# A change to a kernel

A Trainium2 kernel in Tile. Each change is traced through the code before it is run; then its result is given, and at the end why.

## The inputs

From the reference program:

~~~python
kernel_name = 'mk_gnn_resnorm_d1_gnn_r8_6c7342'
_drawn_inputs = setup_inputs
def setup_inputs(seed: int=0):
    np.random.seed(seed)
    _w = jnp.asarray
    def _rec_inputs():
        import jax
        import jax.numpy as jnp
        _gk = jax.random.key(seed)
        x = -0.0005121 + 1.001 * jax.random.normal(jax.random.fold_in(_gk, 1), (12500, 64), jnp.float32)
        _s = jax.random.randint(jax.random.fold_in(_gk, 2), (100000,), 0, 12500, jnp.int32)
        _d = jax.random.randint(jax.random.fold_in(_gk, 3), (100000,), 0, 12500, jnp.int32)
        _loop = jnp.arange(12500, dtype=jnp.int32)
        src = jnp.concatenate([_s, _d, _loop])
        dst = jnp.concatenate([_d, _s, _loop])
        _o = jnp.argsort(dst, stable=True)
        src = src[_o]
        dst = dst[_o]
        edge_attr_32 = 0.000216709 + 1.00012 * jax.random.normal(jax.random.fold_in(_gk, 12), (212500, 32), jnp.float32)
        return (x, src, dst, edge_attr_32)
    x, src, dst, edge_attr_32 = _rec_inputs()
    def _L0_gnn_setup():
        import jax, jax.numpy as jnp
        import numpy as np
        N_NODES = 6250
        N_EDGES = 100000
        D_NODE = 64
        D_EDGE = 32
        D_HID = 128
        def _mlp(x, W1, b1, W2, b2):
            return jax.nn.relu(x @ W1 + b1) @ W2 + b2
        key = jax.random.key(seed)
        ks = jax.random.split(key, 12)
        inp = {'nodes': jax.random.normal(ks[0], (N_NODES, D_NODE), dtype=jnp.float32), 'row': jax.random.randint(ks[1], (N_EDGES,), 0, N_NODES, dtype=jnp.int32), 'col': jax.random.randint(ks[2], (N_EDGES,), 0, N_NODES, dtype=jnp.int32), 'edge_features': jax.random.normal(ks[3], (N_EDGES, D_EDGE), dtype=jnp.float32)}
        d_in_msg = 2 * D_NODE + D_EDGE
        inp['mW1'] = jax.random.normal(ks[4], (d_in_msg, D_HID), dtype=jnp.float32) / np.sqrt(d_in_msg)
        inp['mb1'] = jnp.zeros((D_HID,), dtype=jnp.float32)
        inp['mW2'] = jax.random.normal(ks[5], (D_HID, D_NODE), dtype=jnp.float32) / np.sqrt(D_HID)
        inp['mb2'] = jnp.zeros((D_NODE,), dtype=jnp.float32)
        d_in_upd = 2 * D_NODE
        inp['uW1'] = jax.random.normal(ks[6], (d_in_upd, D_HID), dtype=jnp.float32) / np.sqrt(d_in_upd)
        inp['ub1'] = jnp.zeros((D_HID,), dtype=jnp.float32)
        inp['uW2'] = jax.random.normal(ks[7], (D_HID, D_NODE), dtype=jnp.float32) / np.sqrt(D_HID)
        inp['ub2'] = jnp.zeros((D_NODE,), dtype=jnp.float32)
        return inp
    _L0_gnn_all = _L0_gnn_setup()
    _L0_gnn_in = {k: v for k, v in _L0_gnn_all.items() if k in ('mW1', 'mb1', 'mW2', 'mb2', 'uW1', 'ub1', 'uW2', 'ub2')}
    del _L0_gnn_all
    return {'x': x, 'src': src, 'dst': dst, 'edge_attr_32': edge_attr_32, 'L0_gnn_mW1': _L0_gnn_in['mW1'], 'L0_gnn_mb1': _L0_gnn_in['mb1'], 'L0_gnn_mW2': _L0_gnn_in['mW2'], 'L0_gnn_mb2': _L0_gnn_in['mb2'], 'L0_gnn_uW1': _L0_gnn_in['uW1'], 'L0_gnn_ub1': _L0_gnn_in['ub1'], 'L0_gnn_uW2': _L0_gnn_in['uW2'], 'L0_gnn_ub2': _L0_gnn_in['ub2']}
def setup_inputs(seed=0):
    import zlib
    import numpy as np
    out = dict(_drawn_inputs(seed))
    spreads = {'L0_gnn_mb1': (0.0, 0.1),
     'L0_gnn_mb2': (0.0, 0.1),
     'L0_gnn_ub1': (0.0, 0.437),
     'L0_gnn_ub2': (0.0, 0.358)}
    factors = {}
    for name, (base, spread) in spreads.items():
        noise = np.random.default_rng([zlib.crc32(name.encode()), seed]).standard_normal(out[name].shape)
        drawn = base * np.exp(spread * noise) if base else spread * noise
        out[name] = jnp.asarray(drawn.astype(out[name].dtype))
    for name, factor in factors.items():
        out[name] = (out[name] * factor).astype(out[name].dtype)
    return out
~~~

## The kernel

This version passes the check below. Parts that the changes do not touch are left out, as marked.

~~~python
from contextlib import ExitStack
import numpy as np
import concourse.bass as bass
import concourse.tile as tile
from concourse import mybir
from concourse.masks import make_identity
from concourse._compat import with_exitstack
F32 = mybir.dt.float32
BF16 = mybir.dt.bfloat16
I32 = mybir.dt.int32
AF = mybir.ActivationFunctionType
ALU = mybir.AluOpType
ET = mybir.EngineType
PSUM = bass.MemoryType.PSUM
DRAM = bass.MemoryType.DRAM
P = 128
N = 12500
E = 212500
D = 64
DE = 32
H = 128
EPS = 1e-5
W = 32
# ... lines 24 to 55 stand in the diff
@with_exitstack
def ordered(ctx: ExitStack, tc: tile.TileContext, a, ok):
    nc = tc.nc
    x, out = a["x"], a["out"]
    const = ctx.enter_context(tc.tile_pool(name="const", bufs=1))
# ... lines 61 to 157 stand in the diff
    nc.scalar.dma_start(b2, a["mb2"][:, None])
    u1s = const.tile([D, H], F32, name="u1s")
    nc.scalar.dma_start(u1s, a["uW1"][D:, :])
    ux = const.tile([D + 1, H], F32, name="ux")
    nc.scalar.dma_start(ux[1 : D + 1, :], a["uW1"][:D, :])
    ub1 = const.tile([H, 1], F32, name="ub1")
# ... lines 164 to 172 stand in the diff
    wc = const.tile([H, H], F32, name="wc")
# ... lines 174 to 225 stand in the diff
        return t, c, sum(tiles_of(g))
    def window(g):
        if g >= G:
            return
        if g % SB == 0:
            n = min(SB, G - g)
            _, v = nc.values_load_multi_w_load_instructions(
                start_i[0:1, g : g + n], engines=[ET.SP, ET.DVE], min_val=0, max_val=N - 1,
                skip_runtime_bounds_check_because="they were clamped to the nodes on the chip",
# ... lines 235 to 253 stand in the diff
        pre = prp.tile([P, TG, H], F32, name="pre")
# ... lines 255 to 282 stand in the diff
        nc.vector.tensor_tensor(agg[:, at], sg[:, :W], agg[:, at], ALU.add)
        nc.vector.tensor_tensor(xc[0:1, at], sg[0:1, W:], xc[0:1, at], ALU.add)
    def update(base, p, n):
        rows, q = slice(base, base + p * n), p * n
        def load():
            xin = up.tile([P, 4, D], F32, name="xin")
            nc.sync.dma_start(xin[:p, :n], x[rows, :].rearrange("(p n) d -> p n d", p=p))
            return xin
        def first(xin):
            u_ps = ups.tile([H, CH], F32, name="u_ps")
            nc.tensor.matmul(u_ps[:, :q], wc, agg[:, rows], start=True, stop=False)
# ... lines 294 to 307 stand in the diff
            mv = up.tile([P, 4, nc.vector.BN_AGGR_DIM], F32, name="mv")
            for k in range(n):
                nc.vector.bn_stats(stats[:p, k], y[:p, k])
                nc.vector.bn_aggr(mv[:p, k], stats[:p, k])
            rstd = up.tile([P, 4], F32, name="rstd")
            nc.scalar.activation(rstd[:p, :n], mv[:p, :n, 1], AF.Sqrt, bias=eps[:p])
            return y, mv, rstd
        def third(ymr):
            y, mv, rstd = ymr
            nc.vector.reciprocal(rstd[:p, :n], rstd[:p, :n])
            o = up.tile([P, 4, D], F32, name="o")
            for k in range(n):
                nc.vector.tensor_scalar(
                    o[:p, k], y[:p, k], mv[:p, k, 0:1], rstd[:p, k : k + 1],
                    ALU.subtract, ALU.mult,
# ... lines 323 to 329 stand in the diff
        if not now and waiting and waiting[0][0] <= g:
            steps = waiting.pop(0)[1]
            now = [steps[0](), *steps[1:]]
        elif now:
            got = now[1](now[0])
# ... lines 335 to 352 stand in the diff
            step_update(g - 2)
            add(g - 2, sg)
    while now or waiting:
        step_update(G)
R = 4
FULL = E // (P * R)
TAIL = E - FULL * R * P
LOAD = 8
NEAR = 3
ROWS = (N + P + P - 1) // P * P
SUMS = H + 1
CHUNKS = [(c * P * R, P, R) for c in range(N // (P * R))]
REST = N - len(CHUNKS) * P * R
CHUNKS.append((N - REST, REST // 2, 2))
assert REST % 2 == 0 and REST // 2 <= P and 0 < TAIL < P
@with_exitstack
def unordered(ctx: ExitStack, tc: tile.TileContext, a):
    nc = tc.nc
    x, out, src, dst = a["x"], a["out"], a["src"], a["dst_cols"]
    mW1, mb1, uW1 = a["mW1"], a["mb1"], a["uW1"]
    const = ctx.enter_context(tc.tile_pool(name="zconst", bufs=1))
    dram = ctx.enter_context(tc.tile_pool(name="zdram", bufs=1, space=DRAM))
    NF = FULL * R
    src_sb = const.tile([P, NF + 1], I32, name="zsrc_sb")
    nc.sync.dma_start(src_sb, src)
    dst_sb = const.tile([P, NF + 1], I32, name="zdst_sb")
    nc.scalar.dma_start(dst_sb, dst[:, : NF + 1])
    w1ab = const.tile([D + 1, 2, H], F32, name="w1ab")
    nc.sync.dma_start(w1ab[:D], mW1[0 : 2 * D, :].rearrange("(s k) h -> k s h", s=2))
    nc.vector.memset(w1ab[D : D + 1, 0, :], 0.0)
    nc.sync.dma_start(w1ab[D : D + 1, 1, :], mb1[None, :])
    w1c = const.tile([DE, H], F32, name="w1c")
    nc.sync.dma_start(w1c, mW1[2 * D :, :])
    w2 = const.tile([H, D], F32, name="w2")
    nc.sync.dma_start(w2, a["mW2"])
    b2 = const.tile([1, D], F32, name="zb2")
    nc.sync.dma_start(b2, a["mb2"][None, :])
    u1 = const.tile([D, 2, H], F32, name="u1")
    nc.sync.dma_start(u1, uW1.rearrange("(s k) h -> k s h", s=2))
    u1b = const.tile([H, 1], F32, name="u1b")
    nc.sync.dma_start(u1b, a["ub1"][:, None])
    u2 = const.tile([H, D], F32, name="zu2")
    nc.sync.dma_start(u2, a["uW2"])
    u2b = const.tile([1, D], F32, name="zu2b")
    nc.sync.dma_start(u2b, a["ub2"][None, :])
    xT_sb = const.tile([D + 1, N], F32, name="xT_sb")
    nc.vector.memset(xT_sb[D : D + 1, :], 1.0)
    nc.scalar.dma_start(xT_sb[:D, :], a["xT"])
    ident = const.tile([P, P], F32, name="zident")
    make_identity(nc, ident)
    ones = const.tile([P, P], F32, name="zones")
    nc.vector.memset(ones, 1.0)
    eps = const.tile([P, 1], F32, name="zeps")
    nc.vector.memset(eps, EPS)
    before = const.tile([P, P], F32, name="before")
    nc.gpsimd.affine_select(
        before, ones, pattern=[[-1, P]], base=0, channel_multiplier=1,
        compare_op=ALU.is_gt, fill=0.0,
    )
    spare = const.tile([P, 1], F32, name="spare")
    nc.gpsimd.iota(spare, pattern=[[0, 1]], base=N, channel_multiplier=1,
                   allow_small_or_imprecise_dtypes=True)
    dst_f = const.tile([P, NF + 1], F32, name="zdst_f")
    away = const.tile([P, NF + 1], F32, name="away")
    nc.vector.tensor_copy(dst_f, dst_sb)
    nc.vector.tensor_scalar(away, dst_f, -1.0, spare, ALU.mult, ALU.add)
    tables = [dram.tile([ROWS, SUMS], F32, name=f"sums{r}") for r in range(R)]
    per = ROWS // P
    part = per // 3
    assert part * 3 == per
    with tc.tile_pool(name="zero", bufs=1) as zp:
        zero = zp.tile([P, part * SUMS], F32, name="zzero")
        nc.vector.memset(zero, 0.0)
        for t in tables:
            flat = t.rearrange("(p a) w -> p (a w)", p=P)
            for k in range(3):
                nc.sync.dma_start(flat[:, k * part * SUMS : (k + 1) * part * SUMS], zero)
    by_src = dram.tile([N, H], F32, name="by_src")
    by_dst = dram.tile([N, H], F32, name="zby_dst")
    with tc.tile_pool(name="nodes", bufs=3) as np_, tc.tile_pool(
        name="znodes_ps", bufs=2, space=PSUM
    ) as nps:
        for base, p, n in CHUNKS:
            s = np_.tile([P, R, H], F32, name="za")
            d = np_.tile([P, R, H], F32, name="zb")
            ps = nps.tile([P, R, 2, H], F32, name="zps")
            for k in range(n):
                nc.tensor.matmul(
                    ps[:p, k].rearrange("p s h -> p (s h)"), xT_sb[:, base + k : base + p * n : n],
                    w1ab.rearrange("k s h -> k (s h)"), start=True, stop=True,
                )
            nc.vector.tensor_copy(s[:p, :n], ps[:p, :n, 0, :])
            nc.scalar.activation(d[:p, :n], ps[:p, :n, 1, :], AF.Copy)
            rows = slice(base, base + p * n)
            nc.sync.dma_start(by_src[rows, :].rearrange("(p n) h -> p n h", p=p), s[:p, :n])
            nc.scalar.dma_start(by_dst[rows, :].rearrange("(p n) h -> p n h", p=p), d[:p, :n])
    with tc.tile_pool(name="zef", bufs=3) as efp, tc.tile_pool(
        name="zgather", bufs=NEAR + 2
    ) as gp, tc.tile_pool(name="zedge", bufs=3) as ep, tc.tile_pool(
        name="zedge_ps", bufs=2, space=PSUM
    ) as eps_:
        ef_tiles = {}
        gathered = {}
        span = LOAD * R * P
        def load(b):
            c0, c1 = b * span, min(E, (b + 1) * span)
            if c0 < c1:
                t = efp.tile([DE, span], F32, name="ef_t")
                nc.sync.dma_start(t[:, : c1 - c0], a["efT"][:, c0:c1])
# ... lines 462 to 464 left out
        def gather(g):
            m, p = tiles(g)
            s = gp.tile([P, R, H], F32, name="zs")
            d = gp.tile([P, R, H], F32, name="zd")
            for j in range(m):
                t = g * R + j
                for o, table, idx in ((s, by_src, src_sb), (d, by_dst, dst_sb)):
                    nc.gpsimd.indirect_dma_start(
                        out=o[:p, j, :], out_offset=None, in_=table[:, :],
                        in_offset=bass.IndirectOffsetOnAxis(ap=idx[:p, t : t + 1], axis=0),
                    )
            gathered[g] = s, d
        def edges(g):
            m, p = tiles(g)
            t0 = g * R
            row = eps_.tile([P, R, P], F32, name="row")
            same = ep.tile([P, R, P], F32, name="same")
            sums = ep.tile([P, R, SUMS], F32, name="sums")
            earlier = ep.tile([P, R], F32, name="earlier")
            unused = ep.tile([P, P], F32, name="unused")
            rows_to = ep.tile([P, R], I32, name="rows_to")
            go = ep.tile([P, R], F32, name="go")
            for j in range(m):
                nc.tensor.transpose(
                    row[:p, j, :p], dst_f[:p, t0 + j : t0 + j + 1].to_broadcast([p, p]),
                    ident[:p, :p],
                )
            for j in range(m):
                col = dst_f[:p, t0 + j : t0 + j + 1]
                nc.vector.scalar_tensor_tensor(
                    same[:p, j, :p], row[:p, j, :p], col, ones[:p, :p],
                    op0=ALU.is_equal, op1=ALU.mult, accum_out=sums[:p, j, H:SUMS],
                )
                nc.vector.scalar_tensor_tensor(
                    unused[:p, :p], row[:p, j, :p], col, before[:p, :p],
                    op0=ALU.is_equal, op1=ALU.mult, accum_out=earlier[:p, j : j + 1],
                )
            nc.vector.scalar_tensor_tensor(
                go[:p, :m], earlier[:p, :m], 0.0, away[:p, t0 : t0 + m],
                op0=ALU.is_gt, op1=ALU.mult,
            )
            nc.vector.tensor_tensor(rows_to[:p, :m], go[:p, :m], dst_f[:p, t0 : t0 + m], ALU.add)
# ... lines 507 to 511 left out
            s, d = gathered.pop(g)
            pre = ep.tile([P, R, H], F32, name="zpre")
            nc.vector.tensor_tensor(pre[:p, :m], hp[:p, :m], s[:p, :m], ALU.add)
            nc.vector.tensor_tensor(pre[:p, :m], pre[:p, :m], d[:p, :m], ALU.add)
            h = ep.tile([P, R, H], F32, name="zh")
            nc.scalar.activation(h[:p, :m], pre[:p, :m], AF.Relu)
# ... lines 518 to 520 left out
            nc.scalar.activation(sums[:p, :m, :H], sp[:p, :m], AF.Copy)
            for j in range(m):
                nc.gpsimd.indirect_dma_start(
                    out=tables[j][:, :],
                    out_offset=bass.IndirectOffsetOnAxis(ap=rows_to[:p, j : j + 1], axis=0),
                    in_=sums[:p, j, :], in_offset=None, compute_op=ALU.add,
# ... lines 527 to 529 left out
        for g in range(NEAR):
            gather(g)
        for g in range(FULL + 1):
            if g % LOAD == 0:
                load(g // LOAD + 2)
            if g + NEAR <= FULL:
                gather(g + NEAR)
            edges(g)
    with tc.tile_pool(name="zupd", bufs=2) as up, tc.tile_pool(
        name="zupd_in", bufs=2
    ) as ip, tc.tile_pool(name="zupd_ps", bufs=2, space=PSUM) as ups, tc.tile_pool(
        name="zupd_ps1", bufs=1, space=PSUM
    ) as ups1:
        for base, p, n in CHUNKS:
            rows = slice(base, base + p * n)
            q = p * n
            tab = ip.tile([P, R, R, SUMS], F32, name="tab")
            for r in range(R):
                eng = nc.sync if r % 2 else nc.scalar
                eng.dma_start(
                    tab[:p, r, :n], tables[r][rows, :].rearrange("(p n) w -> p n w", p=p)
                )
            xin = ip.tile([P, R, D], F32, name="zxin")
            nc.sync.dma_start(xin[:p, :n], x[rows, :].rearrange("(p n) d -> p n d", p=p))
            nc.vector.tensor_tensor(tab[:p, 0, :n], tab[:p, 0, :n], tab[:p, 1, :n], ALU.add)
            nc.vector.tensor_tensor(tab[:p, 2, :n], tab[:p, 2, :n], tab[:p, 3, :n], ALU.add)
            nc.vector.tensor_tensor(tab[:p, 0, :n], tab[:p, 0, :n], tab[:p, 2, :n], ALU.add)
            hT_ps = ups.tile([H, P * R], F32, name="hT_ps")
            cT_ps = ups1.tile([1, P * R], F32, name="cT_ps")
            for k in range(n):
                nc.tensor.transpose(hT_ps[:, k * p : (k + 1) * p], tab[:p, 0, k, :H], ident[:p, :p])
                nc.tensor.transpose(cT_ps[:, k * p : (k + 1) * p], tab[:p, 0, k, H:SUMS],
                                    ident[:p, :p])
            hT = up.tile([H, P * R], F32, name="hT")
            nc.scalar.activation(hT[:, :q], hT_ps[:, :q], AF.Copy)
            cT = up.tile([1, P * R], F32, name="cT")
            nc.vector.tensor_copy(cT[:, :q], cT_ps[:, :q])
            ag_ps = ups1.tile([D, P * R], F32, name="ag_ps")
            nc.tensor.matmul(ag_ps[:, :q], w2, hT[:, :q], start=True, stop=False)
            nc.tensor.matmul(ag_ps[:, :q], b2, cT[:, :q], start=False, stop=True)
            ag = up.tile([D, P * R], F32, name="ag")
            nc.vector.tensor_copy(ag[:, :q], ag_ps[:, :q])
            xk = up.tile([D, P * R], F32, name="xk")
            for k in range(n):
                nc.vector.tensor_copy(xk[:, k * p : (k + 1) * p],
                                      xT_sb[:D, base + k : base + q : n])
            u_ps = ups.tile([H, P * R], F32, name="zu_ps")
            nc.tensor.matmul(u_ps[:, :q], u1[:, 0, :], xk[:, :q], start=True, stop=False)
            nc.tensor.matmul(u_ps[:, :q], u1[:, 1, :], ag[:, :q], start=False, stop=True)
            u = up.tile([H, P * R], F32, name="zu")
            nc.scalar.activation(u[:, :q], u_ps[:, :q], AF.Relu, bias=u1b)
            o_ps = ups.tile([P, R, D], F32, name="o_ps")
            for k in range(n):
                nc.tensor.matmul(o_ps[:p, k], u[:, k * p : (k + 1) * p], u2,
                                 start=True, stop=False)
                nc.tensor.matmul(o_ps[:p, k], ones[:1, :p], u2b, start=False, stop=True)
            y = up.tile([P, R, D], F32, name="zy")
            nc.vector.tensor_tensor(y[:p, :n], o_ps[:p, :n], xin[:p, :n], ALU.add)
            stats = up.tile([P, R, nc.vector.BN_STATS_DIM], F32, name="zstats")
            mv = up.tile([P, R, nc.vector.BN_AGGR_DIM], F32, name="zmv")
            for k in range(n):
                nc.vector.bn_stats(stats[:p, k], y[:p, k])
                nc.vector.bn_aggr(mv[:p, k], stats[:p, k])
            rstd = up.tile([P, R], F32, name="zrstd")
            nc.scalar.activation(rstd[:p, :n], mv[:p, :n, 1], AF.Sqrt, bias=eps[:p])
            nc.vector.reciprocal(rstd[:p, :n], rstd[:p, :n])
            o = up.tile([P, R, D], F32, name="zo")
            for k in range(n):
                nc.vector.tensor_scalar(
                    o[:p, k], y[:p, k], mv[:p, k, 0:1], rstd[:p, k : k + 1],
                    ALU.subtract, ALU.mult,
                )
            nc.sync.dma_start(out[rows, :].rearrange("(p n) d -> p n d", p=p), o[:p, :n])
@with_exitstack
def gnn_layer(ctx: ExitStack, tc: tile.TileContext, a):
    nc = tc.nc
    flag = ctx.enter_context(tc.tile_pool(name="flag", bufs=1))
    ok = flag.tile([1, 1], I32, name="ok")
    with tc.manual_schedule():
        ordered(tc, a, ok)
    good = nc.values_load(ok[0:1, 0:1], min_val=0, max_val=1,
                          skip_runtime_bounds_check_because="a comparison's result")
    with tc.If(good == 0):
        with tc.manual_schedule():
            unordered(tc, a)
def kernel(**inputs):
    import concourse.bacc as bacc
    from concourse.bass_utils import run_bass_kernel_spmd
    v = {k.removeprefix("L0_gnn_"): np.asarray(a) for k, a in inputs.items()}
    x, ef = v["x"], v["edge_attr_32"]
    def padded(d, n, fill):
        return np.concatenate([d, np.full(n - len(d), fill, d.dtype)])
    arrays = {
# ... lines 623 to 629 stand in the diff
        "mW2T": v["mW2"].T,
    }
    for k in ("mW1", "mb1", "mW2", "mb2", "uW1", "ub1", "uW2", "ub2"):
        arrays[k] = v[k]
    nc = bacc.Bacc("TRN2", target_bir_lowering=False, num_devices=1)
    given, args = {}, {}
    for k, a in arrays.items():
        given[f"in_{k}"] = a = np.ascontiguousarray(a)
        args[k] = nc.dram_tensor(f"in_{k}", a.shape, mybir.dt.from_np(a.dtype),
                                 kind="ExternalInput").ap()
    args["out"] = nc.dram_tensor("out", (N, D), F32, kind="ExternalOutput").ap()
    with tile.TileContext(nc) as tc:
        gnn_layer(tc, args)
    r = run_bass_kernel_spmd(nc, [given], core_ids=[0])
    return r.results[0]["out"]
~~~

## The check

Each version is built for the chip and then run in the instruction-level simulator with its race detector on. The run must end, and the outputs must be finite and agree with the reference within bounds. A version can fail by a data race, a semaphore race, a deadlock, NaN or inf, wrong values, a read of memory that it has not written, or a refusal by the build. The simulator fills memory that was never written with NaN and refuses most reads of bytes that still belong to an earlier tile. Tile gives a tile its slot at its first write; tiles of one tag take their slots in the order in which the code first writes them, while other ready work may be reordered; a deadlock over slots is found when the kernel is built.

## Change 1, to the kernel above

~~~diff
--- before.py
+++ after.py
@@ -24,32 +24,26 @@
 TG = 3
 GE = TG * P
 G = (E + GE - 1) // GE
-GB = (G + P - 1) // P
 SB = 4
-AHEAD = 12
+AHEAD = 16
+NEXT = 4
 NT = (E + P - 1) // P
 NP = N + 44
 CH = 512
 def tiles_of(g):
     n = min(GE, E - g * GE)
     return [min(P, n - j * P) for j in range((n + P - 1) // P)]
-def runs(sizes):
-    if len(set(sizes)) == 1:
-        return [(0, len(sizes), sizes[0])]
-    return [(j, 1, p) for j, p in enumerate(sizes)]
 def plan():
     import math
-    ends = [c * CH for c in range(1, N // CH + 1)] + [N]
-    chunks, b, g = [], 0, 0
-    for e in ends:
-        while g < G:
-            q = min(1.0, g * GE / E)
-            margin = 6.0 * math.sqrt((E - N) * q * (1 - q)) * N / E + 6
-            if g * GE * N / E - margin >= e:
-                break
-            g += 1
+    def node(g, sign):
+        q = min(1.0, g * GE / E)
+        return g * GE * N / E + sign * (6.0 * math.sqrt((E - N) * q * (1 - q)) * N / E + 6)
+    chunks, b = [], 0
+    for e in [c * CH for c in range(1, N // CH + 1)] + [N]:
+        opens = next((g for g in range(G) if node(g, 1) + W >= b), G)
+        closes = next((g for g in range(G) if node(g, -1) >= e), G)
         n = e - b
-        chunks.append((b, P, n // P, g) if n % P == 0 else (b, n // 2, 2, g))
+        chunks.append((b, *((P, n // P) if n % P == 0 else (n // 2, 2)), opens, closes))
         b = e
     return chunks
 PLAN = plan()
@@ -61,97 +55,87 @@
     dram = ctx.enter_context(tc.tile_pool(name="dram", bufs=1, space=DRAM))
     gp = ctx.enter_context(tc.tile_pool(name="gather", bufs=AHEAD + 2))
     stp = ctx.enter_context(tc.tile_pool(name="st", bufs=3))
-    bp = ctx.enter_context(tc.tile_pool(name="bout", bufs=3))
+    bp = ctx.enter_context(tc.tile_pool(name="bout", bufs=2))
+    iop = ctx.enter_context(tc.tile_pool(name="iota_ps", bufs=1, space=PSUM))
+    ups = ctx.enter_context(tc.tile_pool(name="upd_ps", bufs=1, space=PSUM))
     early = ctx.enter_context(ExitStack())
     temp = early.enter_context(tc.tile_pool(name="temp", bufs=1))
-    ones = const.tile([P, P], F32, name="ones")
-    nc.vector.memset(ones, 1.0)
-    xc = const.tile([D + 1, NP], F32, name="xc")
-    nc.sync.dma_start(xc[0:1, :].rearrange("o (p n) -> o p n", p=P), ones[:, : NP // P])
-    w1 = const.tile([D + 1, 2, H], F32, name="w1")
-    nc.vector.memset(w1[0:1, 0, :], 0.0)
-    nc.scalar.dma_start(w1[1 : D + 1], a["mW1"][0 : 2 * D, :].rearrange("(s k) h -> k s h", s=2))
-    nc.scalar.dma_start(w1[0:1, 1, :], a["mb1"][None, :])
-    step = 2048
-    for i, c0 in enumerate(range(0, N, step)):
-        c1 = min(N, c0 + step)
-        (nc.scalar, nc.sync)[i % 2].dma_start(xc[1 : D + 1, c0:c1], a["xT"][:, c0:c1])
     src_sb = const.tile([P, NT], I32, name="src_sb")
-    nc.sync.dma_start(src_sb, a["src"])
-    NW = 8
-    wm = [const.tile([2 * DE, H], F32, name=f"wm{i}") for i in range(NW)]
-    for t in wm:
-        nc.scalar.dma_start(t[DE:, :], a["mW1"][2 * D :, :])
+    first = AHEAD * TG
+    nc.sync.dma_start(src_sb[:, :first], a["src"][:, :first])
+    gathered = {}
+    def gather(g):
+        s = gp.tile([P, TG, D + W], F32, name="s")
+        for j, p in enumerate(tiles_of(g)):
+            t = g * TG + j
+            nc.gpsimd.indirect_dma_start(
+                out=s[:p, j, :D], out_offset=None, in_=x[:, :],
+                in_offset=bass.IndirectOffsetOnAxis(ap=src_sb[:p, t : t + 1], axis=0),
+            )
+        gathered[g] = s
     iota_i = const.tile([P, W], F32, name="iota_i")
     nc.gpsimd.iota(iota_i, pattern=[[1, W]], base=0, channel_multiplier=0,
                    allow_small_or_imprecise_dtypes=True)
-    place = const.tile([W, 1], F32, name="place")
-    nc.gpsimd.iota(place, pattern=[[0, 1]], base=0, channel_multiplier=1,
-                   allow_small_or_imprecise_dtypes=True)
     ident = const.tile([P, P], F32, name="ident")
     make_identity(nc, ident)
-    ident_b = const.tile([P, P], BF16, name="ident_b")
-    nc.vector.tensor_copy(ident_b, ident)
+    for g in range(AHEAD):
+        gather(g)
+    ones = const.tile([P, P], F32, name="ones")
+    nc.vector.memset(ones, 1.0)
     eps = const.tile([P, 1], F32, name="eps")
     nc.vector.memset(eps, EPS)
-    by_src = dram.tile([N, H], F32, name="by_src")
-    by_dst = dram.tile([N + W, H], F32, name="by_dst")
     zero = const.tile([W, H], F32, name="zero")
     nc.vector.memset(zero, 0.0)
-    nps = early.enter_context(tc.tile_pool(name="nodes_ps", bufs=4, space=PSUM))
-    def table(s, to):
-        for i, (base, p, n, _) in enumerate(PLAN):
-            ps = nps.tile([P, 4, H], F32, name="ps")
-            for k in range(n):
-                nc.tensor.matmul(ps[:p, k], xc[:, base + k : base + p * n : n], w1[:, s, :],
-                                 start=True, stop=True)
-            t = bp.tile([P, 4, H], F32, name="t")
-            if i % 2:
-                nc.vector.tensor_copy(t[:p, :n], ps[:p, :n])
-            else:
-                nc.scalar.activation(t[:p, :n], ps[:p, :n], AF.Copy)
-            (nc.scalar, nc.sync)[i % 2].dma_start(
-                to[base : base + p * n, :].rearrange("(p n) h -> p n h", p=p), t[:p, :n])
-    table(0, by_src)
-    gathered = {}
-    def gather(g):
-        s = gp.tile([P, TG, H], F32, name="s")
-        for j, p in enumerate(tiles_of(g)):
-            t = g * TG + j
-            nc.gpsimd.indirect_dma_start(
-                out=s[:p, j, :], out_offset=None, in_=by_src[:, :],
-                in_offset=bass.IndirectOffsetOnAxis(ap=src_sb[:p, t : t + 1], axis=0),
-            )
-        gathered[g] = s
-    for g in range(AHEAD):
-        gather(g)
-    nc.sync.dma_start(by_dst[N:, :], zero)
-    table(1, by_dst)
-    dst_i = temp.tile([P, GB, GE], I32, name="dst_i")
-    nc.sync.dma_start(dst_i, a["dst_rows"].rearrange("(b p) e -> p b e", p=P))
-    dst_f = temp.tile([P, GB, GE], F32, name="dst_f")
-    nc.vector.tensor_copy(dst_f, dst_i)
-    dl = const.tile([P, GB, GE], BF16, name="dl")
-    for b in range(GB):
-        nc.vector.tensor_scalar(dl[:, b, :], dst_f[:, b, :], dst_f[:, b, 0:1], None, ALU.subtract)
-    dlc = const.tile([P, G * TG], F32, name="dlc")
+    iota = iop.tile([P, W], F32, name="iota")
+    nc.vector.tensor_copy(iota, iota_i)
+    xc = const.tile([D + 1, NP], F32, name="xc")
+    first_i = temp.tile([P, G], I32, name="first_i")
+    nc.sync.dma_start(first_i, a["firsts"].to_broadcast([P, G]))
     dlc_i = temp.tile([P, G * TG], I32, name="dlc_i")
     nc.sync.dma_start(dlc_i, a["dst_cols"])
-    first_i = temp.tile([P, G], I32, name="first_i")
-    nc.sync.dma_start(first_i, a["firsts"].to_broadcast([P, G]))
+    nc.sync.dma_start(xc[0:1, :].rearrange("o (p n) -> o p n", p=P), ones[:, : NP // P])
+    w1b = const.tile([D + 1, H], F32, name="w1b")
+    nc.scalar.dma_start(w1b[0:1, :], a["mb1"][None, :])
+    nc.scalar.dma_start(w1b[1 : D + 1, :], a["mW1"][D : 2 * D, :])
+    cuts = [0, 3 * CH, 12 * CH, N]
+    for c0, c1 in zip(cuts, cuts[1:]):
+        nc.scalar.dma_start(xc[1 : D + 1, c0:c1], a["xT"][:, c0:c1])
+    NW = 6
+    wm = [const.tile([P, H], F32, name=f"wm{i}") for i in range(NW)]
+    for t in wm:
+        nc.sync.dma_start(t[:D, :], a["mW1"][:D, :])
+        nc.sync.dma_start(t[D + W :, :], a["mW1"][2 * D :, :])
+    nc.sync.dma_start(src_sb[:, first:], a["src"][:, first:])
     first_f = temp.tile([P, G], F32, name="first_f")
     nc.vector.tensor_copy(first_f, first_i)
+    start_f = temp.tile([1, G], F32, name="start_f")
+    nc.vector.tensor_scalar(start_f, first_f[0:1, :], 0.0, float(N - 1), ALU.max, ALU.min)
+    start_i = const.tile([1, G], I32, name="start_i")
+    nc.vector.tensor_copy(start_i, start_f)
+    dlc = const.tile([P, G * TG], F32, name="dlc")
     nc.vector.tensor_copy(dlc, dlc_i)
     nc.vector.tensor_tensor(
         dlc.rearrange("p (g j) -> p g j", j=TG), dlc.rearrange("p (g j) -> p g j", j=TG),
         first_f.unsqueeze(2).to_broadcast([P, G, TG]), ALU.subtract,
     )
-    start_f = temp.tile([1, G], F32, name="start_f")
-    nc.vector.tensor_scalar(start_f, first_f[0:1, :], 0.0, float(N - 1), ALU.max, ALU.min)
-    start_i = const.tile([1, G], I32, name="start_i")
-    nc.vector.tensor_copy(start_i, start_f)
-    agg = const.tile([P, NP], F32, name="agg")
-    nc.vector.memset(agg, 0.0)
+    by_dst = dram.tile([N + W, H], F32, name="by_dst")
+    nc.sync.dma_start(by_dst[N:, :], zero)
+    tables = list(PLAN)
+    def table():
+        base, p, n, _, _ = tables.pop(0)
+        ps = ups.tile([H, CH], F32, name="u_ps").rearrange("p (n h) -> p n h", n=4)
+        for k in range(n):
+            nc.tensor.matmul(ps[:p, k], xc[:, base + k : base + p * n : n], w1b,
+                             start=True, stop=True)
+        t = bp.tile([P, 4, H], F32, name="t")
+        nc.scalar.activation(t[:p, :n], ps[:p, :n], AF.Copy)
+        nc.scalar.dma_start(
+            by_dst[base : base + p * n, :].rearrange("(p n) h -> p n h", p=p), t[:p, :n])
+    def tables_for(g):
+        while tables and tables[0][3] <= g:
+            table()
+    SOON = NEXT + 4
+    tables_for(SOON)
     w2t = const.tile([D, H], F32, name="w2t")
     nc.scalar.dma_start(w2t, a["mW2T"])
     b2 = const.tile([D, 1], F32, name="b2")
@@ -164,9 +148,9 @@
     nc.scalar.dma_start(ub1, a["ub1"][:, None])
     u2 = const.tile([H, D], F32, name="u2")
     nc.scalar.dma_start(u2, a["uW2"])
-    u2b = const.tile([1, D], F32, name="u2b")
-    nc.scalar.dma_start(u2b, a["ub2"][None, :])
-    wps = nps.tile([P, 4, H], F32, name="ps")
+    u2b = const.tile([P, D], F32, name="u2b")
+    nc.scalar.dma_start(u2b, a["ub2"][None, :].to_broadcast([P, D]))
+    wps = ups.tile([H, CH], F32, name="u_ps").rearrange("p (n h) -> p n h", n=4)
     nc.tensor.matmul(wps[:, 0], w2t, u1s, start=True, stop=True)
     nc.tensor.matmul(wps[0:1, 1], b2, u1s, start=True, stop=True)
     nc.tensor.matmul(wps[:, 2, 0:1], u1s, b2, start=True, stop=True)
@@ -174,52 +158,46 @@
     nc.vector.tensor_copy(wc, wps[:, 0])
     nc.vector.tensor_copy(ux[0:1, :], wps[0:1, 1])
     nc.vector.tensor_tensor(ub1, ub1, wps[:, 2, 0:1], ALU.subtract)
-    valid = temp.tile([P, GB], F32, name="valid")
-    nc.vector.memset(valid, 0.0)
-    off = temp.tile([P, GE], F32, name="off")
-    for b in range(GB):
-        p = min(P, G - b * P)
-        nc.vector.tensor_scalar(off[:p], dst_f[:p, b, :], dst_f[:p, b, 0:1], (1 - W) / 2,
-                                ALU.subtract, ALU.add)
-        nc.vector.tensor_tensor(off[:p], off[:p], off[:p], ALU.mult)
-        nc.vector.tensor_scalar(off[:p], off[:p], ((W - 1) / 2) ** 2, 0.0, ALU.is_le, ALU.add,
-                                accum_out=valid[:p, b : b + 1])
+    off = temp.tile([P, G * TG], F32, name="off")
+    valid = temp.tile([P, 1], F32, name="valid")
+    nc.vector.scalar_tensor_tensor(off, dlc, 1.0 - W, dlc, op0=ALU.add, op1=ALU.mult)
+    nc.vector.tensor_scalar(off, off, 0.0, 0.0, ALU.is_le, ALU.add, accum_out=valid)
     bound = temp.tile([1, G], F32, name="bound")
-    lim, g0 = 0, 0
-    for base, p, n, g in PLAN:
-        if g > g0:
-            nc.vector.memset(bound[:, g0:g], float(lim))
-        g0, lim = g, base + p * n
-    if g0 < G:
-        nc.vector.memset(bound[:, g0:], float(lim))
-    late = temp.tile([1, G], F32, name="late")
-    nlate = temp.tile([1, 1], F32, name="nlate")
-    nc.vector.tensor_tensor(late, start_f, bound, ALU.is_lt)
-    nc.vector.tensor_reduce(nlate, late, mybir.AxisListType.X, ALU.add)
-    vps = nps.tile([P, 4, H], F32, name="ps")
-    nc.tensor.matmul(vps[0:1, 0, :GB], ones[:, 0:1], valid, start=True, stop=True)
+    wrong = temp.tile([1, 2, G], F32, name="wrong")
+    lo, hi = np.zeros(G), np.full(G, float(N))
+    for base, p, n, opens, closes in PLAN:
+        lo[closes:] = base + p * n
+        hi[:opens] = np.minimum(hi[:opens], base - W)
+    def steps(v):
+        at = [0, *(np.flatnonzero(np.diff(v)) + 1).tolist(), len(v)]
+        return [(i, j, float(v[i])) for i, j in zip(at, at[1:])]
+    for k, (v, op) in enumerate(((lo, ALU.is_lt), (hi, ALU.is_gt))):
+        for i, j, value in steps(v):
+            nc.vector.memset(bound[:, i:j], value)
+        nc.vector.tensor_tensor(wrong[:, k], start_f, bound, op)
+    nwrong = temp.tile([1, 1], F32, name="nwrong")
+    nc.vector.tensor_reduce(nwrong, wrong, mybir.AxisListType.XY, ALU.add)
+    vps = ups.tile([H, CH], F32, name="u_ps")
+    nc.tensor.matmul(vps[0:1, 0:1], ones[:, 0:1], valid, start=True, stop=True)
     nv = temp.tile([1, 1], F32, name="nv")
-    nc.vector.tensor_reduce(nv, vps[0:1, 0, :GB], mybir.AxisListType.X, ALU.add)
-    nc.vector.tensor_tensor(nv, nv, nlate, ALU.subtract)
+    nc.vector.tensor_tensor(nv, vps[0:1, 0:1], nwrong, ALU.subtract)
     nc.vector.tensor_scalar(ok, nv, float(E), None, ALU.is_equal)
+    agg = const.tile([P, NP], F32, name="agg")
+    nc.vector.memset(agg, 0.0)
     early.close()
     ep = ctx.enter_context(tc.tile_pool(name="edge", bufs=3))
     up = ctx.enter_context(tc.tile_pool(name="upd", bufs=2))
-    iop = ctx.enter_context(tc.tile_pool(name="iota_ps", bufs=1, space=PSUM))
-    bcp = ctx.enter_context(tc.tile_pool(name="bc_ps", bufs=2, space=PSUM))
+    xtp = ctx.enter_context(tc.tile_pool(name="xt_ps", bufs=2, space=PSUM))
     prp = ctx.enter_context(tc.tile_pool(name="pre_ps", bufs=2, space=PSUM))
     sgp = ctx.enter_context(tc.tile_pool(name="sg_ps", bufs=2, space=PSUM))
-    ups = ctx.enter_context(tc.tile_pool(name="upd_ps", bufs=1, space=PSUM))
-    iota = iop.tile([P, W], F32, name="iota")
-    nc.vector.tensor_copy(iota, iota_i)
-    counts = const.tile([W, G], F32, name="counts")
-    st, starts, hs, ohs = {}, {}, {}, {}
+    counts = const.tile([D + W, G], F32, name="counts")
+    st, starts, hs = {}, {}, {}
     def inputs(b):
         if b * SB >= G:
             return
         c0, c1 = b * SB * GE, min(E, (b + 1) * SB * GE)
-        t = stp.tile([2 * DE, SB * GE], F32, name="st")
-        nc.sync.dma_start(t[DE:, : c1 - c0], a["efT"][:, c0:c1])
+        t = stp.tile([P, SB * GE], F32, name="st")
+        nc.sync.dma_start(t[D + W :, : c1 - c0], a["efT"][:, c0:c1])
         st[b] = t
     def columns(g):
         t, c = st[g // SB], (g % SB) * GE
@@ -235,19 +213,24 @@
             )
             for i in range(n):
                 starts[g + i] = v[i]
-        nc.sync.dma_start(wm[g % NW][:W, :], by_dst[bass.ds(starts[g], W), :])
-    def places(g):
+        nc.sync.dma_start(wm[g % NW][D : D + W, :], by_dst[bass.ds(starts[g], W), :])
+    def onehot(g):
         if g >= G:
             return
+        nc.vector.tensor_tensor(
+            gathered[g][:, :, D:], iota.unsqueeze(1).to_broadcast([P, TG, W]),
+            dlc[:, g * TG : (g + 1) * TG].unsqueeze(2).to_broadcast([P, TG, W]), ALU.is_equal,
+        )
+    def turn(g):
+        if g >= G:
+            return
+        s = gathered[g]
         t, c, n = columns(g)
-        b, k = divmod(g, P)
-        bc = bcp.tile([W, GE], F32, name="bc")
-        nc.tensor.matmul(bc[:, :n], ident_b[:, k : k + 1].to_broadcast([P, W]), dl[:, b, :n],
-                         start=True, stop=True)
-        nc.vector.tensor_scalar(
-            t[:W, c : c + n], bc[:, :n], place, 0.0, ALU.is_equal, ALU.add,
-            accum_out=counts[:, g : g + 1],
-        )
+        xt = xtp.tile([D + W, GE], F32, name="xt")
+        for j, p in enumerate(tiles_of(g)):
+            nc.tensor.transpose(xt[:, j * P : j * P + p], s[:p, j, :], ident[:p, :p])
+        nc.scalar.activation(t[: D + W, c : c + n], xt[:, :n], AF.Copy,
+                             accum_out=counts[:, g : g + 1])
     def hidden(g):
         t, c, n = columns(g)
         sizes = tiles_of(g)
@@ -255,28 +238,21 @@
         for j, p in enumerate(sizes):
             nc.tensor.matmul(pre[:p, j, :], t[:, c + j * P : c + j * P + p], wm[g % NW],
                              start=True, stop=True)
-        s = gathered.pop(g)
-        z = ep.tile([P, TG, H], F32, name="z")
         h = ep.tile([P, TG, H], F32, name="h")
-        for j, m, p in runs(sizes):
-            nc.vector.tensor_tensor(z[:p, j : j + m], pre[:p, j : j + m], s[:p, j : j + m],
-                                    ALU.add)
-            nc.scalar.activation(h[:p, j : j + m], z[:p, j : j + m], AF.Relu)
-        oh = ep.tile([P, TG, W], F32, name="oh")
-        nc.vector.tensor_tensor(
-            oh, iota.unsqueeze(1).to_broadcast([P, TG, W]),
-            dlc[:, g * TG : (g + 1) * TG].unsqueeze(2).to_broadcast([P, TG, W]), ALU.is_equal,
-        )
-        hs[g], ohs[g] = h, oh
+        if len(set(sizes)) == 1:
+            nc.scalar.activation(h, pre, AF.Relu)
+        else:
+            for j, p in enumerate(sizes):
+                nc.scalar.activation(h[:p, j, :], pre[:p, j, :], AF.Relu)
+        hs[g] = h
     def sums(g):
-        h, oh = hs.pop(g), ohs.pop(g)
+        h, s = hs.pop(g), gathered.pop(g)
         sizes = tiles_of(g)
         sg = sgp.tile([P, 2 * W], F32, name="sg")
+        nc.tensor.transpose(sg[0:1, W:], counts[D:, g : g + 1], ident[D : D + W, D : D + W])
         for j, p in enumerate(sizes):
-            nc.tensor.matmul(sg[:, :W], h[:p, j, :], oh[:p, j, :],
+            nc.tensor.matmul(sg[:, :W], h[:p, j, :], s[:p, j, D:],
                              start=j == 0, stop=j == len(sizes) - 1)
-        nc.tensor.matmul(sg[0:1, W:], counts[:, g : g + 1], ident[:W, :W],
-                         start=True, stop=True)
         return sg
     def add(g, sg):
         at = bass.ds(starts.pop(g), W)
@@ -294,14 +270,15 @@
             nc.tensor.matmul(u_ps[:, :q], ux, xc[:, rows], start=False, stop=True)
             u = up.tile([H, CH], F32, name="u")
             nc.scalar.activation(u[:, :q], u_ps[:, :q], AF.Relu, bias=ub1)
+            nc.vector.tensor_tensor(xin[:p, :n], xin[:p, :n],
+                                    u2b[:p].unsqueeze(1).to_broadcast([p, n, D]), ALU.add)
             return xin, u
         def second(xu):
             xin, u = xu
             o_ps = ups.tile([H, CH], F32, name="u_ps")[:, : 4 * D].rearrange(
                 "p (n d) -> p n d", n=4)
             for k in range(n):
-                nc.tensor.matmul(o_ps[:p, k], u[:, k:q:n], u2, start=True, stop=False)
-                nc.tensor.matmul(o_ps[:p, k], ones[:1, :p], u2b, start=False, stop=True)
+                nc.tensor.matmul(o_ps[:p, k], u[:, k:q:n], u2, start=True, stop=True)
             y = up.tile([P, 4, D], F32, name="y")
             nc.vector.tensor_tensor(y[:p, :n], o_ps[:p, :n], xin[:p, :n], ALU.add)
             stats = up.tile([P, 4, nc.vector.BN_STATS_DIM], F32, name="stats")
@@ -323,7 +300,7 @@
                 )
             nc.sync.dma_start(out[rows, :].rearrange("(p n) d -> p n d", p=p), o[:p, :n])
         return [load, first, second, third]
-    waiting = [(g, update(base, p, n)) for base, p, n, g in PLAN]
+    waiting = [(closes, update(base, p, n)) for base, p, n, _, closes in PLAN]
     now = []
     def step_update(g):
         nonlocal now
@@ -335,18 +312,21 @@
             now = [got, *now[2:]] if len(now) > 2 else []
     inputs(0)
     inputs(1)
-    for g in range(6):
+    for g in range(NEXT):
         window(g)
-    places(0)
-    places(1)
+    onehot(0)
+    onehot(1)
+    turn(0)
     for g in range(G + 2):
         if g < G:
             if g % SB == 0:
                 inputs(g // SB + 2)
             if g + AHEAD < G:
                 gather(g + AHEAD)
-            window(g + 6)
-            places(g + 2)
+            tables_for(g + SOON)
+            window(g + NEXT)
+            onehot(g + 2)
+            turn(g + 1)
             hidden(g)
         if g > 1:
             sg = sums(g - 2)
@@ -623,7 +603,6 @@
         "x": x,
         "xT": x.T,
         "src": padded(v["src"], NT * P, 0).reshape(NT, P).T,
-        "dst_rows": padded(v["dst"], GB * P * GE, -1).reshape(GB * P, GE),
         "dst_cols": padded(v["dst"], G * TG * P, -1).reshape(G * TG, P).T,
         "firsts": v["dst"][::GE].reshape(1, G),
         "efT": ef.T,
~~~

### Trace

1. Hunks in order.
- Constants: AHEAD 16, NEXT 4; PLAN entries gain `opens` and `closes`.
- Setup: `by_src`, `dl` and `place` go. Tile `s` becomes [P,3,96], gathered from `x`. `wm` becomes six [128,128] tiles. The `by_dst` tables are made lazily through PSUM tag `u_ps`. Pools `iop` and `ups` open earlier.
- `u2b` becomes a broadcast [P,D]; `wps` moves to `u_ps`.
- Validity check is built from `dlc`, with `lo` and `hi` bounds; `counts` is [96,G]; `st` is [128,1536].
- `window` writes `wm[64:96]`; new `onehot` and `turn`, new PSUM pool `xtp`.
- `hidden` applies Relu straight from PSUM; `sums` gains a transpose of counts.
- `update` adds the bias on VectorE.
- Loop offsets change; `dst_rows` is dropped.

2. Sizes. G = ceil(212500/384) = 554. The last group g=553 has 212500−212352 = 148 edges, so sizes [128,20]. NT = 1661 and G·TG = 1662. NP = 12544.

3. PSUM. iota 1 bank, `u_ps` 1 (2048 B), `xt` 1536 B ×2, `pre` 1536 B ×2, `sg` ×2: 8 of 8 banks. The pool fits exactly.

4. SBUF per partition.
- const: src_sb 6644, xc 50176, agg 50176, dlc 6648, start_i 2216, counts 2216, wm 3072, small tiles about 5500. Sum about 126.7 KB.
- gather 18×1152 = 20736; st 3×6144 = 18432; bout 4096. Running sum about 170 KB.
- temp: first_i, first_f, start_f, bound 4×2216; dlc_i and off 2×6648; wrong 4432. About 26.6 KB.
- Early peak is about 196.6 KB, or 192 KiB, against about 208 KiB usable.
- After `early.close()`: edge 4608 and upd about 10.5 KB, which is smaller than temp.

5. Gather slots. Does gather(g+16) wait on work that comes later? At trip g, gather(g+16) is issued before sums(g−2), which is the last reader of s(g−2). Live tiles are g−2..g+16, 19 tiles against 18 bufs.
- g=0 and g=1 allocate tiles 16 and 17, filling all 18 slots.
- g=2 allocates tile 18, which needs the slot of tile 0. Its last reader is `sg = sums(g - 2)`, later in the same trip.
- The gather sits on the GpSimd queue. sums(0) on TensorE needs h(0), s(0) and counts; before it on TensorE come tables, turn(3) and hidden(2), which need only gathers 2 and 3, long issued.
- No instruction of other engines in trip 2 needs tile 18. The GpSimd queue carries only gathers in the loop.
- The instructions form no cycle provided the scheduler can defer the gather's first write.
- In the earlier version s was popped in hidden(g), so tiles g..g+12 made 13 against 14 and the wait never pointed forward in program order.
- The kernel runs under `tc.manual_schedule()`. If the order is taken as written, the release of tile 0 is traced after the write needing its slot. This stays an open risk of a slot deadlock at build.

6. Partitions of matmul. `t` rows 0:64 hold x[src]ᵀ, rows 64:96 the one-hot transposed, rows 96:128 edge features. `wm` rows are mW1[:64], the window of `by_dst`, and mW1[128:]. `by_dst` = x·mW1[64:128] + mb1·xc[0]. The assignment of halves equals the old w1[:,0] for src and w1[:,1] for dst.

7. Is xc[0] still 1 when a late table reads it? `add` changes `xc[0:1, at]`. Table with `opens` is emitted at trip opens−8. The hi bound demands start ≤ base−W for g < opens, so adds of groups before opens touch only columns below base. Adds emitted before the table are groups ≤ opens−11, all below opens. The window read at trip g is for group g+4, and tables up to opens ≤ g+8 are emitted just before. Rows start..start+31 lie below the base of any unopened chunk by the same bound. Chunk 0 has opens=0. The final chunk base 12288, n=212, gives p=106, n=2, and it opens well before G. Rows N..N+31 are zeroed.

8. Window slots. NW=6; window(g+4) overwrites wm[(g+4)%6], last read by hidden(g−2), which was traced earlier. A write after read in program order, tracked.

9. onehot and turn. onehot(g+2) writes `gathered[g][:, :, D:]` on all partitions; gathered(g+2) exists, since pops happen only for g−2. turn(g+1) reads `s[:p, j, :]`, 96 columns. Columns :64 of rows :p come from the gather, 64:96 from onehot. For g=553, j=1 reads only 20 rows and j=2 is never read. The transpose output is [96,p], fp32 into PSUM. The copy writes `t[:96, c:c+n]`. st(b) for g+1 was made by inputs two blocks ahead; inputs(b+2) at g=4b reuses the slot of block b−1, whose last reader hidden(4b−1) is earlier. All bytes of t that hidden reads are written.

10. counts. `accum_out=counts[:, g:g+1]` on a ScalarE Copy sums along the free dimension: rows 64:96 give edges per window place. A Copy with an accumulator output: the scalar pages allow the accumulator for any function and note special operand handling for Copy, without a prohibition stated. A refusal remains possible. Rows 0:64 hold finite unused sums.

11. Transpose in sums. Input `counts[64:96, g]` is [32,1], identity `ident[64:96,64:96]`, both starting at partition 64, a legal row position. Output `sg[0:1, 32:64]`. It runs on row tile (64,0), a 32-row tile; the next matmul into `sg[:, :W]` uses all 128 rows and writes the same bank, quadrant 0 included. The Trainium skill, page "PSUM — Partial Sum Buffer", says different row tiles may not write one bank at once, measured for row tiles of one tiling mode; under Tile, by the Tile page, two TensorE instructions get queue order only. Here a 32-row tile is followed by a full-array matmul, whose rows include 64:96. The earlier version had row tile (0,0) of 32 rows next to a full matmul. For g=553 the second matmul has 20 rows at position 0, but a 128-row matmul stands between it and the transpose. Overlapping row groups make concurrency unlikely, yet this is the riskiest new access. Written-bits: the transpose comes first; the start matmul clears bits but not data, so the counts survive, and j=1,2 accumulate on columns set by j=0.

12. Validity. off = (dlc−31)·dlc ≤ 0 exactly for 0..31. Padding: −1−first is negative, product positive, not counted. The sum equals E. `bound` is fully written by `steps` twice. `wrong` [1,2,G] reduces over XY to one value.

13. `u_ps` with one buf. Each of table, first and second allocates, writes and evacuates within one call, so no tile stays live across another allocation. `xin` bias add runs in place after its load; second uses start and stop per k with disjoint columns.

14. Ranking. No fault is certain from the printed lines. The open ones are the 19-against-18 gather slots under manual scheduling (step 5, met at build), the Copy accumulator (build), and the row-tile write into `sg` (run). The gather wait is acyclic since only the GpSimd queue blocks and `sums(g - 2)` does not depend on it. The forecast is a pass with moderate confidence; the riskiest access is the transpose into `sg[0:1, W:]`, closed by the full-row matmul that follows it.

Verdict before the run: it passes the check (chance of passing: 55 in 100).

### Result

The version failed with a data race.

~~~text
PsumBankConflict: PSUM bank conflict (core 0): PE WRITE(sg_19536) and the earlier PE WRITE(sg_19536) both use PSUM bank 7, partitions 0-31, and nothing orders them: the earlier instruction is PE instruction #5781 and engine PE is only synchronized with PE instructions through #5776. PSUM collision: two Tensor Engine matmuls from different row tiles (stationary operands at SBUF partitions 64 and 0, tiling mode 32x128) write the same PSUM bank quadrant (partitions 0-0 and 0-127) without ordering. The PE array runs different row tiles of one tiling mode concurrently; on trn2 this is NRT error 1004 (PSUM_COLLISION) at 4 or more fp32 columns per matmul and silently wrong sums at 1-2 columns.
Prior Instruction I-19537 :  PE Matmult wait:S[DVE_49]>=2088 out=[dt.float32@sg_19536_set+32:[[64, 1], [1, 32]]] in=[dt.float32@ident_88_set+8256:[[128, 32], [1, 32]], dt.float32@counts_416_set+36009:[[554, 32], [1, 1]]] start_tensor_calc=True stop_tensor_calc=True is_transpose=True tile_size=(32, 32) tile_position=(64, 0)  update:S[PE_49]++1
Current Instruction I-19539 :  PE Matmult wait:S[Activation_49]>=1182 out=[dt.float32@sg_19536_set:[[64, 128], [1, 32]]] in=[dt.float32@s_19130_set+160:[[288, 20], [1, 32]], dt.float32@h_19519_set+128:[[384, 20], [1, 128]]] start_tensor_calc=False stop_tensor_calc=True tile_size=(32, 128) tile_position=(0, 0)  update:S[PE_49]++1
~~~

## Trying a fix

Step 11 names this pair but lets the full-row matmul between them stand as order. In the prior instruction, the counts offset 36009 = 64·554 + 553, so it is the transpose of `counts[D:, g : g + 1]` for g=553, with tile_size (32, 32) at tile_position (64, 0). The current instruction reads `h` at offset 128, which is j=1: 20 rows, tile_size (32, 128) at (0, 0). Both write bank 7, partitions 0-31, as different row tiles of 32 rows, and PE is synchronized only through #5776. Moving the counts to partitions 64 to 95 and the line `nc.tensor.transpose(sg[0:1, W:], counts[D:, ...` set it off. A repair must start that stationary operand at partition 0. All eight PSUM banks are taken, so contracting over all 96 rows with identity columns 64 to 95 serves without another bank.

~~~diff
--- before.py
+++ after.py
@@ -250,5 +250,6 @@
         sizes = tiles_of(g)
         sg = sgp.tile([P, 2 * W], F32, name="sg")
-        nc.tensor.transpose(sg[0:1, W:], counts[D:, g : g + 1], ident[D : D + W, D : D + W])
+        nc.tensor.matmul(sg[0:1, W:], counts[:, g : g + 1], ident[: D + W, D : D + W],
+                         start=True, stop=True)
         for j, p in enumerate(sizes):
             nc.tensor.matmul(sg[:, :W], h[:p, j, :], s[:p, j, D:],
~~~

Every write into `sg` now starts its stationary operand at partition 0, so no two row tiles at different positions meet in the bank. Rows 0 to 63 of `counts` are written, finite sums multiplied by zero; the rows above pass through the identity as small integers. The output keeps its 32 columns and no space is added. The remaining risk is a wrong value or accumulator fault that the race hid, since the run stopped in the last group before outputs were compared. Chance of passing: 87 in 100.

The patched version passed the check.

The run confirms that reading `counts` from partition 0 removes the conflict and that outputs agree; the patched version was not run on a chip. The patch cures the fault, adds no wait and keeps the change's layout; it gives up only the 32-row transpose. "A repair must start that stationary operand at partition 0" is too strong: a wait between the two writes would also order them. The other printed TensorE writes start their operands at partition 0 and need no mending.

## Why change 1 failed

The rule comes from the Trainium skill, "PSUM — Partial Sum Buffer": TensorE writes from different row tiles of one tiling mode into one bank and quadrant need ordering from software; the skill's page on Tile says that two TensorE instructions get queue order only. Before the change the counts matmul with `ident[:W, :W]` shared row position 0 with the 20-row matmul.

Harm on a chip is unsettled. The skill's measurement is for row tiles of one tiling mode, and the report gives both writes tiling mode 32x128, but here a full-array matmul runs in between.

The trace in hindsight. Step 11 found the right pair and dismissed it: "a 128-row matmul stands between it and the transpose". It assumed that an intervening matmul orders two row tiles, though it had just stated that "two TensorE instructions get queue order only". Step 14 repeated this: "closed by the full-row matmul that follows it".

The comparison "row tile (0,0) of 32 rows next to a full matmul" was false for g=553. There the earlier version's counts matmul followed the 20-row matmul, and it was safe because both sat at row position 0.

The other two risks, the gather slots (step 5) and the Copy accumulator (step 10), were not faults in this check. The patched version leaves both unchanged and passed.

To carry over. When a change moves the operands of a small matmul or transpose to another start partition, list the row tile of every TensorE write into the same PSUM tile, including the short tail group whose few rows shrink its tile. A full-array matmul between two different row tiles did not count as ordering them in this check.
